# Shorter start and end of the grouped-conv pipeline: first chunk loaded in pieces, parameter setup split by consumer, w2 placement moved to the hardware DMA queues, last chunk stored per tile

A Trainium2 kernel in raw Bass, reviewed for correctness before it was run.

## The reference

~~~python
import numpy as np
import jax
import jax.numpy as jnp
def _softmax(x, axis=-1):
    return jax.nn.softmax(x, axis=axis)
def _gelu(x):
    return jax.nn.gelu(x, approximate=True)
def _silu(x):
    return jax.nn.silu(x)
def _sigmoid(x):
    return jax.nn.sigmoid(x)
def _layernorm(x, axis=-1, eps=1e-5):
    m = jnp.mean(x, axis=axis, keepdims=True)
    v = jnp.var(x, axis=axis, keepdims=True)
    return (x - m) / jnp.sqrt(v + eps)
def _scatter_add(tgt, idx, src, axis=0):
    return tgt.at[idx].add(src)
def _segment_sum(src, seg, n):
    return jax.ops.segment_sum(src, seg, n)
kernel_name = 'mk_conv_seq_d1_conv_nhwc512_499dba'
def setup_inputs(seed: int = 0):
    np.random.seed(seed)
    _w = jnp.asarray
    def _rec_inputs():
        import jax
        import jax.numpy as jnp
        _gk = jax.random.key(seed)
        x = -8.268e-05 + 0.9999 * jax.random.normal(jax.random.fold_in(_gk, 1), (32, 56, 56, 512), jnp.float32)
        return x
    x = _rec_inputs()
    def _L0_conv_setup():
        import jax, jax.numpy as jnp
        import numpy as np
        EPS = 0.001
        G = 8
        def bn(x, gamma, beta, mean, var):
            return gamma * (x - mean) * jax.lax.rsqrt(var + EPS) + beta
        def group_conv1x1(x, w, b):
            n, h, wd, c = x.shape
            g = w.shape[0]
            xg = x.reshape(n, h, wd, g, c // g)
            y = jnp.einsum('nhwgc,gcd->nhwgd', xg, w)
            return y.reshape(n, h, wd, -1) + b
        def channel_shuffle(x, g):
            n, h, w, c = x.shape
            return x.reshape(n, h, w, g, c // g).transpose(0, 1, 2, 4, 3).reshape(n, h, w, c)
        def depthwise3x3(x, w, b):
            c = x.shape[-1]
            y = jax.lax.conv_general_dilated(x, w, window_strides=(1, 1), padding='SAME', dimension_numbers=('NHWC', 'HWIO', 'NHWC'), feature_group_count=c)
            return y + b
        key = jax.random.key(seed)
        ks = jax.random.split(key, 4)
        N, H, W, C = (32, 56, 56, 512)
        B = C // 4
        d = {'x': jax.random.normal(ks[0], (N, H, W, C), jnp.float32), 'w1': jax.random.normal(ks[1], (G, C // G, B // G), jnp.float32) * 0.05, 'b1': jnp.zeros((B,), jnp.float32), 'dw_w': jax.random.normal(ks[2], (3, 3, 1, B), jnp.float32) * 0.05, 'dw_b': jnp.zeros((B,), jnp.float32), 'w2': jax.random.normal(ks[3], (G, B // G, C // G), jnp.float32) * 0.05, 'b2': jnp.zeros((C,), jnp.float32)}
        for i, ch in [(1, B), (2, B), (3, B), (4, C)]:
            d[f'bn{i}_g'] = jnp.ones((ch,), jnp.float32)
            d[f'bn{i}_b'] = jnp.zeros((ch,), jnp.float32)
            d[f'bn{i}_m'] = jnp.zeros((ch,), jnp.float32)
            d[f'bn{i}_v'] = jnp.ones((ch,), jnp.float32)
        return d
    _L0_conv_all = _L0_conv_setup()
    _L0_conv_in = {k: v for k, v in _L0_conv_all.items() if k in ('w1', 'b1', 'bn1_g', 'bn1_b', 'bn1_m', 'bn1_v', 'dw_w', 'dw_b', 'bn2_g', 'bn2_b', 'bn2_m', 'bn2_v', 'bn3_g', 'bn3_b', 'bn3_m', 'bn3_v', 'w2', 'b2', 'bn4_g', 'bn4_b', 'bn4_m', 'bn4_v', )}
    del _L0_conv_all
    return {
        "x": x,
        "L0_conv_w1": _L0_conv_in["w1"],
        "L0_conv_b1": _L0_conv_in["b1"],
        "L0_conv_bn1_g": _L0_conv_in["bn1_g"],
        "L0_conv_bn1_b": _L0_conv_in["bn1_b"],
        "L0_conv_bn1_m": _L0_conv_in["bn1_m"],
        "L0_conv_bn1_v": _L0_conv_in["bn1_v"],
        "L0_conv_dw_w": _L0_conv_in["dw_w"],
        "L0_conv_dw_b": _L0_conv_in["dw_b"],
        "L0_conv_bn2_g": _L0_conv_in["bn2_g"],
        "L0_conv_bn2_b": _L0_conv_in["bn2_b"],
        "L0_conv_bn2_m": _L0_conv_in["bn2_m"],
        "L0_conv_bn2_v": _L0_conv_in["bn2_v"],
        "L0_conv_bn3_g": _L0_conv_in["bn3_g"],
        "L0_conv_bn3_b": _L0_conv_in["bn3_b"],
        "L0_conv_bn3_m": _L0_conv_in["bn3_m"],
        "L0_conv_bn3_v": _L0_conv_in["bn3_v"],
        "L0_conv_w2": _L0_conv_in["w2"],
        "L0_conv_b2": _L0_conv_in["b2"],
        "L0_conv_bn4_g": _L0_conv_in["bn4_g"],
        "L0_conv_bn4_b": _L0_conv_in["bn4_b"],
        "L0_conv_bn4_m": _L0_conv_in["bn4_m"],
        "L0_conv_bn4_v": _L0_conv_in["bn4_v"],
    }
def reference(x, L0_conv_w1, L0_conv_b1, L0_conv_bn1_g, L0_conv_bn1_b, L0_conv_bn1_m, L0_conv_bn1_v, L0_conv_dw_w, L0_conv_dw_b, L0_conv_bn2_g, L0_conv_bn2_b, L0_conv_bn2_m, L0_conv_bn2_v, L0_conv_bn3_g, L0_conv_bn3_b, L0_conv_bn3_m, L0_conv_bn3_v, L0_conv_w2, L0_conv_b2, L0_conv_bn4_g, L0_conv_bn4_b, L0_conv_bn4_m, L0_conv_bn4_v):
    import jax
    import jax.numpy as jnp
    def _L0_conv_ref(x, w1, b1, bn1_g, bn1_b, bn1_m, bn1_v, dw_w, dw_b, bn2_g, bn2_b, bn2_m, bn2_v, bn3_g, bn3_b, bn3_m, bn3_v, w2, b2, bn4_g, bn4_b, bn4_m, bn4_v):
        import jax, jax.numpy as jnp
        import numpy as np
        EPS = 0.001
        G = 8
        def bn(x, gamma, beta, mean, var):
            return gamma * (x - mean) * jax.lax.rsqrt(var + EPS) + beta
        def group_conv1x1(x, w, b):
            n, h, wd, c = x.shape
            g = w.shape[0]
            xg = x.reshape(n, h, wd, g, c // g)
            y = jnp.einsum('nhwgc,gcd->nhwgd', xg, w)
            return y.reshape(n, h, wd, -1) + b
        def channel_shuffle(x, g):
            n, h, w, c = x.shape
            return x.reshape(n, h, w, g, c // g).transpose(0, 1, 2, 4, 3).reshape(n, h, w, c)
        def depthwise3x3(x, w, b):
            c = x.shape[-1]
            y = jax.lax.conv_general_dilated(x, w, window_strides=(1, 1), padding='SAME', dimension_numbers=('NHWC', 'HWIO', 'NHWC'), feature_group_count=c)
            return y + b
        h = group_conv1x1(x, w1, b1)
        h = jax.nn.relu(bn(h, bn1_g, bn1_b, bn1_m, bn1_v))
        h = channel_shuffle(h, G)
        h = bn(depthwise3x3(h, dw_w, dw_b), bn2_g, bn2_b, bn2_m, bn2_v)
        h = bn(h, bn3_g, bn3_b, bn3_m, bn3_v)
        h = bn(group_conv1x1(h, w2, b2), bn4_g, bn4_b, bn4_m, bn4_v)
        return jax.nn.relu(x + h)
    def _gn(v, G=32, eps=1e-5):
        B_, H_, W_, C_ = v.shape
        g = v.reshape(B_, H_, W_, G, C_ // G)
        m = jnp.mean(g, axis=(1, 2, 4), keepdims=True)
        s = jnp.var(g, axis=(1, 2, 4), keepdims=True)
        return ((g - m) / jnp.sqrt(s + eps)).reshape(v.shape)
    def _ln_c(v, eps=1e-6):
        m = jnp.mean(v, axis=-1, keepdims=True)
        s = jnp.var(v, axis=-1, keepdims=True)
        return (v - m) / jnp.sqrt(s + eps)
    def _ln_t(v, eps=1e-5):
        m = jnp.mean(v, axis=-1, keepdims=True)
        s = jnp.var(v, axis=-1, keepdims=True)
        return (v - m) / jnp.sqrt(s + eps)
    def _to_tokens(v):
        B_, H_, W_, C_ = v.shape
        return v.reshape(B_, H_ * W_, C_)
    def _from_tokens(t, like):
        return t.reshape(like.shape)
    x = _L0_conv_ref(x, L0_conv_w1, L0_conv_b1, L0_conv_bn1_g, L0_conv_bn1_b, L0_conv_bn1_m, L0_conv_bn1_v, L0_conv_dw_w, L0_conv_dw_b, L0_conv_bn2_g, L0_conv_bn2_b, L0_conv_bn2_m, L0_conv_bn2_v, L0_conv_bn3_g, L0_conv_bn3_b, L0_conv_bn3_m, L0_conv_bn3_v, L0_conv_w2, L0_conv_b2, L0_conv_bn4_g, L0_conv_bn4_b, L0_conv_bn4_m, L0_conv_bn4_v)
    return x
_drawn_inputs = setup_inputs
def setup_inputs(seed=0):
    import zlib
    import numpy as np
    out = dict(_drawn_inputs(seed))
    spreads = {'L0_conv_b1': (0.0, 0.8),
     'L0_conv_bn1_g': (1.0, 0.6),
     'L0_conv_bn1_b': (0.0, 0.8),
     'L0_conv_bn1_m': (0.0, 0.8),
     'L0_conv_bn1_v': (1.0, 0.6),
     'L0_conv_dw_b': (0.0, 0.373),
     'L0_conv_bn2_g': (1.0, 0.6),
     'L0_conv_bn2_b': (0.0, 0.349),
     'L0_conv_bn2_m': (0.0, 0.349),
     'L0_conv_bn2_v': (1.0, 0.6),
     'L0_conv_bn3_g': (1.0, 0.6),
     'L0_conv_bn3_b': (0.0, 0.461),
     'L0_conv_bn3_m': (0.0, 0.344),
     'L0_conv_bn3_v': (1.0, 0.6),
     'L0_conv_b2': (0.0, 0.1),
     'L0_conv_bn4_g': (1.0, 0.577),
     'L0_conv_bn4_b': (0.0, 0.1),
     'L0_conv_bn4_m': (0.0, 0.1),
     'L0_conv_bn4_v': (1.0, 0.6)}
    factors = {'L0_conv_w1': 6.776, 'L0_conv_dw_w': 5.215}
    for name, (base, spread) in spreads.items():
        noise = np.random.default_rng([zlib.crc32(name.encode()), seed]).standard_normal(out[name].shape)
        drawn = base * np.exp(spread * noise) if base else spread * noise
        out[name] = jnp.asarray(drawn.astype(out[name].dtype))
    for name, factor in factors.items():
        out[name] = (out[name] * factor).astype(out[name].dtype)
    return out
~~~

## The kernel before

This version passed the check below.

~~~python
import concourse.bass as bass
from concourse import mybir
from contextlib import ExitStack
FP32 = mybir.dt.float32
BF16 = mybir.dt.bfloat16
ALU = mybir.AluOpType
ACT = mybir.ActivationFunctionType
P = 128
N_IMG, H, W, C = 32, 56, 56, 512
GROUPS = 8
B = C // 4
KC = C // P
CIN, MID = C // GROUPS, B // GROUPS
EPS = 1e-3
TILES = 7
CHUNK = TILES * P
HALF_ROWS = CHUNK // W // 2
HALF = HALF_ROWS * W
HALVES_PER_IMAGE = H // HALF_ROWS
RING = 7
LOOPS = N_IMG * H * W // CHUNK // RING
LAG = 4
TAP_LAG = 2
FIRST_LOADS = 4
AHEAD = 2
T_BUFS, OUT_BANKS = 2, 3
T_GROUPS = [(0, 1), (2, 3), (4, 5), (6,)]
ACT_SEEDS = [2, 4, 6]
DVE_SEEDS = [t for t in range(TILES) if t not in ACT_SEEDS]
SIDE_TAPS = [(dr, dc) for dc in (-1, 1) for dr in (0, -1, 1)] + [(-1, 0), (1, 0)]
TAP0 = 0
DW_B, G2, B2, M2, V2, G3, B3, M3, V3, C1_B, G1, B1, M1, V1 = range(9, 23)
N_PAR = 23
O_B, O_G4, O_B4, O_M4, O_V4 = range(5)
def tap_column(dr, dc):
    return TAP0 + 3 * (dr + 1) + dc + 1
def row_groups(i):
    groups = []
    for image in range(RING * CHUNK // W // H):
        top, bottom = image * H, (image + 1) * H
        def ready(rows):
            return bottom if rows >= bottom else max(top, rows - 1)
        lo, hi = ready(2 * HALF_ROWS * i), ready(2 * HALF_ROWS * (i + 1))
        if hi > lo:
            groups.append((lo, hi))
    return groups
GROUP_ROWS = [g for i in range(RING) for g in row_groups(i)]
GROUPS_BEFORE = [sum(len(row_groups(j)) for j in range(i)) for i in range(RING + 1)]
def rows_of(x3, lo, hi, dc):
    return x3[:, lo * W:hi * W].rearrange("p (r c) -> p r c", c=W)[:, :, max(0, dc):W + min(0, dc)]
def build(nc, x, w1, w2, par_mid, par_out, out):
    x_c = x.rearrange("(t p) c -> p t c", p=P)
    out_c = out.rearrange("(t p) c -> p t c", p=P)
    ctx = ExitStack()
    with ctx:
        def sb(name, shape):
            return ctx.enter_context(nc.sbuf_tensor(name, shape, FP32))
        def pb(name, banks=1):
            return ctx.enter_context(nc.psum_tensor(name, [P, banks * C], FP32))
        def sem(name):
            return ctx.enter_context(nc.semaphore(name))
        x_sb = sb("x_sb", [P, RING, TILES, C])
        xT = sb("xT", [P, KC, CHUNK])
        r_sb = sb("r_sb", [P, RING * CHUNK])
        s_sb = sb("s_sb", [P, RING * CHUNK])
        w1_sb = sb("w1_sb", [P, KC, 2 * MID])
        w2_sb = sb("w2_sb", [P, C])
        par = sb("par", [P, N_PAR])
        po = sb("po", [P, 5, C])
        bias_sb = sb("bias_sb", [P, C])
        ident = sb("ident", [P, P])
        bias3 = ctx.enter_context(nc.sbuf_tensor("bias3", [P, C], BF16))
        part = ctx.enter_context(nc.sbuf_tensor("part", [P, 3, C], BF16))
        ones = ctx.enter_context(nc.sbuf_tensor("ones", [P, P], BF16))
        beta_b = sb("beta_b", [P, P])
        tmp = sb("tmp", [P, 16])
        newton = sb("newton", [P, C])
        sq_in, sq_out = sb("sq_in", [P, 3 + C]), sb("sq_out", [P, 3 + C])
        t_ps = [pb(f"t_ps{i}", 2) for i in range(T_BUFS)]
        o_ps = [pb(f"o_ps{i}") for i in range(OUT_BANKS)]
        c_ps = pb("c_ps")
        loaded = [sem(f"loaded{i}") for i in range(RING)]
        stored = [sem(f"stored{i}") for i in range(RING)]
        mid_in, w1_in, w2_in, out_in = sem("mid_in"), sem("w1_in"), sem("w2_in"), sem("out_in")
        zeroed = sem("zeroed")
        ident_done = sem("ident_done")
        sqrt_in, sqrt_done = sem("sqrt_in"), sem("sqrt_done")
        prep = sem("prep")
        weights_ready = sem("weights_ready")
        banks_written = sem("banks_written")
        setup_done = sem("setup_done")
        t_done = sem("t_done")
        xt_ready = sem("xt_ready")
        c1_done = sem("c1_done")
        r_ready = sem("r_ready")
        s_begun = sem("s_begun")
        tapped = sem("tapped")
        seeded_dve = sem("seeded_dve")
        seeded_act = sem("seeded_act")
        c2_done = sem("c2_done")
        out_ready = sem("out_ready")
        block = ctx.enter_context(nc.Block())
        def wait(eng, s, count):
            if not (isinstance(count, int) and count <= 0):
                eng.wait_ge(s, count)
        def out_bank(i, t):
            return (TILES * (i % RING) + t) % OUT_BANKS
        def before_in_bank(i, t):
            return next(d for d in range(1, 2 * OUT_BANKS)
                        if out_bank(i + (t - d) // TILES, (t - d) % TILES) == out_bank(i, t))
        def steps(eng, step):
            for i in range(RING):
                step(0, i)
            with eng.Fori(1, LOOPS) as loop:
                for i in range(RING):
                    step(loop, i)
            for i in range(LAG):
                step(LOOPS, i)
        def chunk_exists(loop, i, lag):
            return not isinstance(loop, int) or 0 <= RING * loop + i - lag < RING * LOOPS
        @block.sync
        def _(sp):
            def load(loop, i):
                g = loop * RING + i
                sp.dma_start(x_sb[:, i % RING], x_c[:, bass.ds(g * TILES, TILES), :]).then_inc(loaded[i % RING], 16)
            for i in range(FIRST_LOADS):
                load(0, i)
            def step(loop, i):
                if chunk_exists(loop, i, LAG):
                    g = loop * RING + i - LAG
                    sp.wait_ge(out_ready, (g + 1) * TILES)
                    slot = (i - LAG) % RING
                    sp.dma_start(out_c[:, bass.ds(g * TILES, TILES), :], x_sb[:, slot]).then_inc(stored[slot], 16)
                if chunk_exists(loop, i, -AHEAD) and not (isinstance(loop, int) and RING * loop + i + AHEAD < FIRST_LOADS):
                    ahead = i + AHEAD
                    slot = ahead % RING
                    g = loop * RING + ahead
                    wait(sp, stored[slot], 16 * (loop + ahead // RING))
                    sp.dma_start(x_sb[:, slot], x_c[:, bass.ds(g * TILES, TILES), :]).then_inc(loaded[slot], 16)
            for i in range(RING):
                step(0, i)
            with sp.Fori(1, LOOPS - 1) as loop:
                for i in range(RING):
                    step(loop, i)
            for i in range(RING + LAG):
                step(LOOPS - 1 + i // RING, i % RING)
            for slot in range(RING):
                sp.wait_ge(stored[slot], 16 * LOOPS)
        @block.gpsimd
        def _(pool):
            def place_w2():
                for j in range(MID):
                    pool.dma_start(w2_sb[j:j + MID * (GROUPS - 1) + 1:MID, CIN * (j // 2):CIN * (j // 2 + 1)],
                                   w2[j // 2, GROUPS * (j % 2):GROUPS * (j % 2 + 1), :]).then_inc(w2_in, 16)
            pool.memset(w1_sb[:, :, :], 0.0).then_inc(zeroed, 1)
            pool.memset(w2_sb[:, :], 0.0).then_inc(zeroed, 1)
            pool.memset(ident[:, :], 0.0).then_inc(ident_done, 1)
            pool.wait_ge(ident_done, 1)
            pool.affine_select(out=ident[:, :], in_=ident[:, :], compare_op=ALU.not_equal, fill=1.0, base=0,
                               pattern=[[-1, P]], channel_multiplier=1).then_inc(ident_done, 1)
            pool.wait_ge(zeroed, 2)
            place_w2()
        @block.scalar
        def _(act):
            act.dma_start(par[:, :], par_mid).then_inc(mid_in, 16)
            act.dma_start(po[:, :, :].rearrange("p k c -> p (k c)"),
                          par_out.rearrange("(a k) c -> a (k c)", a=1).broadcast_to([P, 5 * C])).then_inc(out_in, 16)
            act.wait_ge(zeroed, 2)
            w1_g = w1.rearrange("(k e) c m -> e c k m", e=2)
            for e in range(2):
                act.dma_start(w1_sb[e * CIN:(e + 1) * CIN, :, e * MID:(e + 1) * MID], w1_g[e]).then_inc(w1_in, 16)
            act.wait_ge(sqrt_in, 1)
            nc.scalar.activation(sq_out[:, :], sq_in[:, :], ACT.Sqrt).then_inc(sqrt_done, 1)
            act.wait_ge(weights_ready, 1)
            def copy_xt(loop, i, k):
                act.wait_ge(t_done, (loop * RING + i) * len(T_GROUPS) + k + 1)
                tiles = T_GROUPS[k]
                lo, hi = tiles[0] * P, (tiles[-1] + 1) * P
                nc.scalar.copy(xT[:, :, lo:hi].rearrange("p k (t m) -> p t k m", m=P),
                               t_ps[k % T_BUFS][:, 0:len(tiles) * C].rearrange("p (t k m) -> p t k m", k=KC, m=P))\
                    .then_inc(xt_ready, 1)
            def relu_r(loop, i, e):
                act.wait_ge(c1_done, (loop * RING + i) * 2 + e + 1)
                at = ((2 * i + e) % (2 * RING)) * HALF
                nc.scalar.activation(r_sb[:, at:at + HALF], c_ps[:, 0:HALF], ACT.Relu, bias=tmp[:, 15:16],
                                     scale=tmp[:, 14:15]).then_inc(r_ready, 1)
            def centre_tap(loop, i, k):
                act.wait_ge(r_ready, (loop * RING + i) * 2 + 2)
                lo, hi = row_groups(i % RING)[k]
                nc.scalar.activation(s_sb[:, lo * W:hi * W], r_sb[:, lo * W:hi * W], ACT.Copy,
                                     scale=par[:, tap_column(0, 0):tap_column(0, 0) + 1]).then_inc(s_begun, 1)
            def seed(loop, i, t):
                wait(act, out_ready, (loop * RING + i) * TILES + t - before_in_bank(i, t) + 1)
                nc.scalar.copy(o_ps[out_bank(i, t)][:, :], x_sb[:, i % RING, t]).then_inc(seeded_act, 1)
            def relu_out(loop, i, t):
                act.wait_ge(c2_done, (loop * RING + i) * TILES + t + 1)
                nc.scalar.activation(x_sb[:, i % RING, t], o_ps[out_bank(i, t)][:, :], ACT.Relu).then_inc(out_ready, 1)
            def step(loop, i):
                for t in range(TILES):
                    if t % 2 == 0 and chunk_exists(loop, i, 0):
                        copy_xt(loop, i, t // 2)
                    if chunk_exists(loop, i, LAG):
                        if t + 2 in ACT_SEEDS:
                            seed(loop, i - LAG, t + 2)
                        relu_out(loop, i - LAG, t)
                    if t == 0 and chunk_exists(loop, i, 1):
                        relu_r(loop, i - 1, 1)
                    if t in (1, 3) and chunk_exists(loop, i, 1) and t // 2 < len(row_groups((i - 1) % RING)):
                        centre_tap(loop, i - 1, t // 2)
                    if t == 4 and chunk_exists(loop, i, 0):
                        relu_r(loop, i, 0)
            steps(act, step)
        @block.vector
        def _(dve):
            count = [0]
            def then(ins):
                count[0] += 1
                ins.then_inc(prep, 1)
                dve.wait_ge(prep, count[0])
            def col(c):
                return par[:, c:c + 1]
            def tcol(c):
                return tmp[:, c:c + 1]
            dve.wait_ge(mid_in, 16)
            for k, v in enumerate((V1, V2, V3)):
                then(nc.vector.tensor_scalar(sq_in[:, k:k + 1], col(v), EPS, None, ALU.add))
            dve.wait_ge(out_in, 16)
            nc.vector.tensor_scalar(sq_in[:, 3:3 + C], po[:, O_V4, :], EPS, None, ALU.add).then_inc(sqrt_in, 1)
            dve.wait_ge(sqrt_done, 1)
            then(nc.vector.reciprocal(sq_out[:, :], sq_out[:, :]))
            full = [(sq_in[:, 0:3], sq_out[:, 0:3], newton[:, 0:3]), (sq_in[:, 3:3 + C], sq_out[:, 3:3 + C], newton[:, :])]
            for _ in range(2):
                for v, y, n in full:
                    then(nc.vector.tensor_tensor(n, y, y, ALU.mult))
                    then(nc.vector.tensor_tensor(n, n, v, ALU.mult))
                    then(nc.vector.tensor_scalar(n, n, -0.5, 1.5, ALU.mult, ALU.add))
                    then(nc.vector.tensor_tensor(y, y, n, ALU.mult))
            inv1, inv2, inv3, inv4 = sq_out[:, 0:1], sq_out[:, 1:2], sq_out[:, 2:3], sq_out[:, 3:3 + C]
            then(nc.vector.tensor_tensor(tcol(14), col(G1), inv1, ALU.mult))
            then(nc.vector.tensor_tensor(tcol(0), col(C1_B), col(M1), ALU.subtract))
            then(nc.vector.scalar_tensor_tensor(tcol(15), tcol(0), tcol(14), col(B1), ALU.mult, ALU.add))
            then(nc.vector.tensor_tensor(tcol(1), col(G2), inv2, ALU.mult))
            then(nc.vector.tensor_tensor(tcol(2), col(G3), inv3, ALU.mult))
            then(nc.vector.tensor_tensor(tcol(3), tcol(1), tcol(2), ALU.mult))
            then(nc.vector.tensor_tensor(tcol(4), col(DW_B), col(M2), ALU.subtract))
            then(nc.vector.scalar_tensor_tensor(tcol(5), tcol(4), tcol(1), col(B2), ALU.mult, ALU.add))
            then(nc.vector.tensor_tensor(tcol(6), tcol(5), col(M3), ALU.subtract))
            then(nc.vector.scalar_tensor_tensor(tcol(7), tcol(6), tcol(2), col(B3), ALU.mult, ALU.add))
            then(nc.vector.tensor_scalar(par[:, TAP0:TAP0 + 9], par[:, TAP0:TAP0 + 9], tcol(3), None, ALU.mult))
            then(nc.vector.tensor_tensor(newton[:, :], po[:, O_G4, :], inv4, ALU.mult))
            dve.wait_ge(w2_in, 16 * MID)
            then(nc.vector.tensor_tensor(w2_sb[:, :], w2_sb[:, :], newton[:, :], ALU.mult))
            then(nc.vector.tensor_tensor(bias_sb[:, :], po[:, O_B, :], po[:, O_M4, :], ALU.subtract))
            then(nc.vector.tensor_tensor(bias_sb[:, :], bias_sb[:, :], newton[:, :], ALU.mult))
            then(nc.vector.tensor_tensor(bias_sb[:, :], bias_sb[:, :], po[:, O_B4, :], ALU.add))
            then(nc.vector.memset(beta_b[:, :], 1.0))
            then(nc.vector.memset(ones[:, :], 1.0))
            then(nc.vector.memset(bias3[:, :], 0.0))
            nc.vector.tensor_scalar(beta_b[:, :], beta_b[:, :], tcol(7), None, ALU.mult).then_inc(weights_ready, 1)
            dve.wait_ge(banks_written, OUT_BANKS)
            then(nc.vector.tensor_tensor(bias_sb[:, :], bias_sb[:, :], o_ps[0][:, :], ALU.add))
            then(nc.vector.tensor_copy(newton[:, :], bias_sb[:, :]))
            for k in range(3):
                then(nc.vector.tensor_copy(part[:, k], newton[:, :]))
                then(nc.vector.tensor_tensor(newton[:, :], newton[:, :], part[:, k], ALU.subtract))
            for k in range(3):
                nc.vector.tensor_copy(bias3[32 * k:32 * k + 1, :], part[32 * k:32 * k + 1, k]).then_inc(setup_done, 1)
            def seed(loop, i, t):
                before = (loop * RING + i) * TILES + t - before_in_bank(i, t)
                wait(dve, out_ready, before + 1)
                nc.vector.tensor_tensor(o_ps[out_bank(i, t)][:, :], x_sb[:, i % RING, t], bias_sb[:, :],
                                        ALU.add).then_inc(seeded_dve, 1)
            def tap(loop, i, group, k):
                lo, hi = row_groups(i % RING)[group]
                dr, dc = SIDE_TAPS[k]
                n = loop * len(GROUP_ROWS) + GROUPS_BEFORE[i % RING] + (i // RING) * len(GROUP_ROWS) + group
                if k == 0:
                    dve.wait_ge(s_begun, n + 1)
                else:
                    wait_tap(loop, i, group, k)
                a, b = lo, hi
                if dr == -1 and lo % H == 0:
                    a = lo + 1
                if dr == 1 and hi % H == 0:
                    b = hi - 1
                dst = rows_of(s_sb, a, b, -dc)
                nc.vector.scalar_tensor_tensor(dst, rows_of(r_sb, a + dr, b + dr, dc),
                                               par[:, tap_column(dr, dc):tap_column(dr, dc) + 1], dst,
                                               ALU.mult, ALU.add).then_inc(tapped, 1)
            def wait_tap(loop, i, group, k):
                groups = len(row_groups(i % RING))
                done = (loop * len(GROUP_ROWS) + (i // RING) * len(GROUP_ROWS) + GROUPS_BEFORE[i % RING]) * len(SIDE_TAPS)
                dve.wait_ge(tapped, done + (k - 1) * groups + group + 1)
            def step(loop, i):
                work = []
                if chunk_exists(loop, i, TAP_LAG):
                    work = [(group, k) for k in range(len(SIDE_TAPS))
                            for group in range(len(row_groups((i - TAP_LAG) % RING)))]
                for t in range(TILES):
                    if chunk_exists(loop, i, LAG) and t in DVE_SEEDS:
                        seed(loop, i - LAG, t)
                    for group, k in work[t * len(work) // TILES:(t + 1) * len(work) // TILES]:
                        tap(loop, i - TAP_LAG, group, k)
            steps(dve, step)
        @block.tensor
        def _(pe):
            pe.wait_ge(ident_done, 2)
            def write_banks():
                pe.wait_ge(weights_ready, 1)
                for bank in o_ps:
                    nc.tensor.matmul(bank[:, :], beta_b[:, :], w2_sb[:, :], start=True, stop=True).then_inc(banks_written, 1)
                pe.wait_ge(setup_done, 3)
            def transpose_tiles(loop, i, k):
                if k == 0:
                    pe.wait_ge(loaded[i % RING], 16 * (loop + 1))
                wait(pe, xt_ready, (loop * RING + i) * len(T_GROUPS) + k - T_BUFS + 1)
                for m, t in enumerate(T_GROUPS[k]):
                    for b in range(KC):
                        last = nc.tensor.transpose(t_ps[k % T_BUFS][:, (m * KC + b) * P:(m * KC + b + 1) * P],
                                                   x_sb[:, i % RING, t, b * P:(b + 1) * P], ident[:, :])
                last.then_inc(t_done, 1)
            def conv1(loop, i, e):
                if isinstance(loop, int) and loop == 0 and i == 0 and e == 0:
                    pe.wait_ge(w1_in, 32)
                n = (loop * RING + i) * 2 + e
                pe.wait_ge(xt_ready, (loop * RING + i) * len(T_GROUPS) + (len(T_GROUPS) if e else 2))
                wait(pe, r_ready, n)
                for k in range(KC):
                    last = nc.tensor.matmul(c_ps[2 * MID * k:2 * MID * (k + 1), 0:HALF], w1_sb[:, k],
                                            xT[:, k, e * HALF:(e + 1) * HALF], start=True, stop=True)
                last.then_inc(c1_done, 1)
            def conv2(loop, i, t):
                n = loop * RING + i
                if t == 0:
                    j = i % RING
                    last_row = 2 * HALF_ROWS * (j + 1)
                    groups = next(m + 1 for m, (lo, hi) in enumerate(GROUP_ROWS) if hi >= last_row)
                    groups = next(c for c in GROUPS_BEFORE if c >= groups)
                    pe.wait_ge(tapped, ((loop + i // RING) * len(GROUP_ROWS) + groups) * len(SIDE_TAPS))
                at = (i % RING) * CHUNK + t * P
                if t in ACT_SEEDS:
                    pe.wait_ge(seeded_act, n * len(ACT_SEEDS) + ACT_SEEDS.index(t) + 1)
                    nc.tensor.matmul(o_ps[out_bank(i, t)][:, :], ones[:, :], bias3[:, :], start=False, stop=False,
                                     skip_group_check=True)
                else:
                    pe.wait_ge(seeded_dve, n * len(DVE_SEEDS) + DVE_SEEDS.index(t) + 1)
                nc.tensor.matmul(o_ps[out_bank(i, t)][:, :], s_sb[:, at:at + P], w2_sb[:, :], start=False, stop=True,
                                 skip_group_check=True).then_inc(c2_done, 1)
            def step(loop, i):
                if isinstance(loop, int) and loop == 0 and i == 2:
                    write_banks()
                for t in range(TILES):
                    if t % 2 == 0 and chunk_exists(loop, i, 0):
                        transpose_tiles(loop, i, t // 2)
                    if chunk_exists(loop, i, LAG):
                        conv2(loop, i - LAG, t)
                    if t == 0 and chunk_exists(loop, i, 1):
                        conv1(loop, i - 1, 1)
                    if t == 4 and chunk_exists(loop, i, 0):
                        conv1(loop, i, 0)
            steps(pe, step)
INPUTS = ["x", "L0_conv_w1", "L0_conv_w2", "par_mid", "par_out"]
def kernel(x, L0_conv_w1, L0_conv_b1, L0_conv_bn1_g, L0_conv_bn1_b, L0_conv_bn1_m, L0_conv_bn1_v, L0_conv_dw_w,
           L0_conv_dw_b, L0_conv_bn2_g, L0_conv_bn2_b, L0_conv_bn2_m, L0_conv_bn2_v, L0_conv_bn3_g, L0_conv_bn3_b,
           L0_conv_bn3_m, L0_conv_bn3_v, L0_conv_w2, L0_conv_b2, L0_conv_bn4_g, L0_conv_bn4_b, L0_conv_bn4_m,
           L0_conv_bn4_v):
    import numpy as np
    from concourse import bacc
    from concourse.bass_utils import run_bass_kernel_spmd
    shuffled = [np.asarray(a).reshape(-1, B) for a in (
        L0_conv_dw_w, L0_conv_dw_b, L0_conv_bn2_g, L0_conv_bn2_b, L0_conv_bn2_m, L0_conv_bn2_v,
        L0_conv_bn3_g, L0_conv_bn3_b, L0_conv_bn3_m, L0_conv_bn3_v)]
    plain = [np.asarray(a).reshape(1, B) for a in (
        L0_conv_b1, L0_conv_bn1_g, L0_conv_bn1_b, L0_conv_bn1_m, L0_conv_bn1_v)]
    after = np.concatenate(shuffled)
    after = after.reshape(-1, MID, GROUPS).transpose(0, 2, 1).reshape(-1, B)
    par_mid = np.ascontiguousarray(np.concatenate([after] + plain).T)
    par_out = np.stack([np.asarray(a) for a in (
        L0_conv_b2, L0_conv_bn4_g, L0_conv_bn4_b, L0_conv_bn4_m, L0_conv_bn4_v)])
    arrays = {
        "x": np.ascontiguousarray(np.asarray(x).reshape(N_IMG * H * W, C)),
        "L0_conv_w1": np.ascontiguousarray(L0_conv_w1),
        "L0_conv_w2": np.ascontiguousarray(L0_conv_w2),
        "par_mid": par_mid,
        "par_out": par_out,
    }
    nc = bacc.Bacc("TRN2", target_bir_lowering=False, num_devices=1)
    args = [nc.dram_tensor(name, arrays[name].shape, FP32, kind="ExternalInput").ap() for name in INPUTS]
    out = nc.dram_tensor("out", (N_IMG * H * W, C), FP32, kind="ExternalOutput").ap()
    build(nc, *args, out)
    result = run_bass_kernel_spmd(nc, [arrays], core_ids=[0])
    return result.results[0]["out"].reshape(N_IMG, H, W, C)
~~~

## The change

The change shortens the head and tail of a pipeline whose steady state is already tuned. Chunk 0 arrives in four pieces so that the transposes can start on the first two tiles. The block-diagonal placement of w2 is shared between the SP and ACT queues. The setup publishes BN1 and the folded depthwise taps through `bn1_ready` and `taps_ready` as soon as each is known, so ACT no longer waits for all the weights. On SP each step now issues its load before its store, and the last chunk is stored tile by tile as the ReLUs finish.

~~~diff
--- before.py
+++ after.py
@@ -79,14 +79,18 @@
         t_ps = [pb(f"t_ps{i}", 2) for i in range(T_BUFS)]
         o_ps = [pb(f"o_ps{i}") for i in range(OUT_BANKS)]
         c_ps = pb("c_ps")
         loaded = [sem(f"loaded{i}") for i in range(RING)]
+        first_loaded = [sem(f"first_loaded{k}") for k in range(len(T_GROUPS))]
+        last_stored = [sem(f"last_stored{t}") for t in range(TILES)]
         stored = [sem(f"stored{i}") for i in range(RING)]
         mid_in, w1_in, w2_in, out_in = sem("mid_in"), sem("w1_in"), sem("w2_in"), sem("out_in")
         zeroed = sem("zeroed")
         ident_done = sem("ident_done")
         sqrt_in, sqrt_done = sem("sqrt_in"), sem("sqrt_done")
         prep = sem("prep")
+        taps_ready = sem("taps_ready")
+        bn1_ready = sem("bn1_ready")
         weights_ready = sem("weights_ready")
         banks_written = sem("banks_written")
         setup_done = sem("setup_done")
         t_done = sem("t_done")
@@ -102,8 +106,12 @@
         block = ctx.enter_context(nc.Block())
         def wait(eng, s, count):
             if not (isinstance(count, int) and count <= 0):
                 eng.wait_ge(s, count)
+        def place_w2(eng, js):
+            for j in js:
+                eng.dma_start(w2_sb[j:j + MID * (GROUPS - 1) + 1:MID, CIN * (j // 2):CIN * (j // 2 + 1)],
+                              w2[j // 2, GROUPS * (j % 2):GROUPS * (j % 2 + 1), :]).then_inc(w2_in, 16)
         def out_bank(i, t):
             return (TILES * (i % RING) + t) % OUT_BANKS
         def before_in_bank(i, t):
             return next(d for d in range(1, 2 * OUT_BANKS)
@@ -119,48 +127,51 @@
         def chunk_exists(loop, i, lag):
             return not isinstance(loop, int) or 0 <= RING * loop + i - lag < RING * LOOPS
         @block.sync
         def _(sp):
+            for k, tiles in enumerate(T_GROUPS):
+                sp.dma_start(x_sb[:, 0, tiles[0]:tiles[-1] + 1], x_c[:, tiles[0]:tiles[-1] + 1, :])\
+                    .then_inc(first_loaded[k], 16)
+            sp.wait_ge(zeroed, 2)
+            place_w2(sp, range(0, MID // 2))
+            for i in range(1, FIRST_LOADS):
+                sp.dma_start(x_sb[:, i], x_c[:, i * TILES:(i + 1) * TILES, :]).then_inc(loaded[i], 16)
             def load(loop, i):
                 g = loop * RING + i
+                wait(sp, stored[i % RING], 16 * (loop + i // RING))
                 sp.dma_start(x_sb[:, i % RING], x_c[:, bass.ds(g * TILES, TILES), :]).then_inc(loaded[i % RING], 16)
-            for i in range(FIRST_LOADS):
-                load(0, i)
+            def store(loop, i):
+                g = loop * RING + i
+                sp.wait_ge(out_ready, (g + 1) * TILES)
+                sp.dma_start(out_c[:, bass.ds(g * TILES, TILES), :], x_sb[:, i % RING]).then_inc(stored[i % RING], 16)
             def step(loop, i):
+                if chunk_exists(loop, i, -AHEAD) and not (isinstance(loop, int) and RING * loop + i + AHEAD < FIRST_LOADS):
+                    load(loop, i + AHEAD)
                 if chunk_exists(loop, i, LAG):
-                    g = loop * RING + i - LAG
-                    sp.wait_ge(out_ready, (g + 1) * TILES)
-                    slot = (i - LAG) % RING
-                    sp.dma_start(out_c[:, bass.ds(g * TILES, TILES), :], x_sb[:, slot]).then_inc(stored[slot], 16)
-                if chunk_exists(loop, i, -AHEAD) and not (isinstance(loop, int) and RING * loop + i + AHEAD < FIRST_LOADS):
-                    ahead = i + AHEAD
-                    slot = ahead % RING
-                    g = loop * RING + ahead
-                    wait(sp, stored[slot], 16 * (loop + ahead // RING))
-                    sp.dma_start(x_sb[:, slot], x_c[:, bass.ds(g * TILES, TILES), :]).then_inc(loaded[slot], 16)
+                    store(loop, i - LAG)
             for i in range(RING):
                 step(0, i)
             with sp.Fori(1, LOOPS - 1) as loop:
                 for i in range(RING):
                     step(loop, i)
-            for i in range(RING + LAG):
+            for i in range(RING + LAG - 1):
                 step(LOOPS - 1 + i // RING, i % RING)
+            for t in range(TILES):
+                n = (LOOPS * RING - 1) * TILES + t
+                sp.wait_ge(out_ready, n + 1)
+                sp.dma_start(out_c[:, n:n + 1, :], x_sb[:, RING - 1, t:t + 1]).then_inc(last_stored[t], 16)
             for slot in range(RING):
-                sp.wait_ge(stored[slot], 16 * LOOPS)
+                sp.wait_ge(stored[slot], 16 * (LOOPS - (slot == RING - 1)))
+            for t in range(TILES):
+                sp.wait_ge(last_stored[t], 16)
         @block.gpsimd
         def _(pool):
-            def place_w2():
-                for j in range(MID):
-                    pool.dma_start(w2_sb[j:j + MID * (GROUPS - 1) + 1:MID, CIN * (j // 2):CIN * (j // 2 + 1)],
-                                   w2[j // 2, GROUPS * (j % 2):GROUPS * (j % 2 + 1), :]).then_inc(w2_in, 16)
             pool.memset(w1_sb[:, :, :], 0.0).then_inc(zeroed, 1)
             pool.memset(w2_sb[:, :], 0.0).then_inc(zeroed, 1)
             pool.memset(ident[:, :], 0.0).then_inc(ident_done, 1)
             pool.wait_ge(ident_done, 1)
             pool.affine_select(out=ident[:, :], in_=ident[:, :], compare_op=ALU.not_equal, fill=1.0, base=0,
                                pattern=[[-1, P]], channel_multiplier=1).then_inc(ident_done, 1)
-            pool.wait_ge(zeroed, 2)
-            place_w2()
         @block.scalar
         def _(act):
             act.dma_start(par[:, :], par_mid).then_inc(mid_in, 16)
             act.dma_start(po[:, :, :].rearrange("p k c -> p (k c)"),
@@ -168,24 +179,29 @@
             act.wait_ge(zeroed, 2)
             w1_g = w1.rearrange("(k e) c m -> e c k m", e=2)
             for e in range(2):
                 act.dma_start(w1_sb[e * CIN:(e + 1) * CIN, :, e * MID:(e + 1) * MID], w1_g[e]).then_inc(w1_in, 16)
-            act.wait_ge(sqrt_in, 1)
-            nc.scalar.activation(sq_out[:, :], sq_in[:, :], ACT.Sqrt).then_inc(sqrt_done, 1)
-            act.wait_ge(weights_ready, 1)
+            place_w2(act, range(MID // 2, MID))
+            for k, (lo, hi) in enumerate(((0, 3), (3, 3 + C))):
+                act.wait_ge(sqrt_in, k + 1)
+                nc.scalar.activation(sq_out[:, lo:hi], sq_in[:, lo:hi], ACT.Sqrt).then_inc(sqrt_done, 1)
             def copy_xt(loop, i, k):
                 act.wait_ge(t_done, (loop * RING + i) * len(T_GROUPS) + k + 1)
                 tiles = T_GROUPS[k]
                 lo, hi = tiles[0] * P, (tiles[-1] + 1) * P
                 nc.scalar.copy(xT[:, :, lo:hi].rearrange("p k (t m) -> p t k m", m=P),
                                t_ps[k % T_BUFS][:, 0:len(tiles) * C].rearrange("p (t k m) -> p t k m", k=KC, m=P))\
                     .then_inc(xt_ready, 1)
             def relu_r(loop, i, e):
+                if isinstance(loop, int) and loop == 0 and i == 0 and e == 0:
+                    act.wait_ge(bn1_ready, 1)
                 act.wait_ge(c1_done, (loop * RING + i) * 2 + e + 1)
                 at = ((2 * i + e) % (2 * RING)) * HALF
                 nc.scalar.activation(r_sb[:, at:at + HALF], c_ps[:, 0:HALF], ACT.Relu, bias=tmp[:, 15:16],
                                      scale=tmp[:, 14:15]).then_inc(r_ready, 1)
             def centre_tap(loop, i, k):
+                if isinstance(loop, int) and loop == 0 and i == 0:
+                    act.wait_ge(taps_ready, 1)
                 act.wait_ge(r_ready, (loop * RING + i) * 2 + 2)
                 lo, hi = row_groups(i % RING)[k]
                 nc.scalar.activation(s_sb[:, lo * W:hi * W], r_sb[:, lo * W:hi * W], ACT.Copy,
                                      scale=par[:, tap_column(0, 0):tap_column(0, 0) + 1]).then_inc(s_begun, 1)
@@ -221,33 +237,37 @@
                 return par[:, c:c + 1]
             def tcol(c):
                 return tmp[:, c:c + 1]
             dve.wait_ge(mid_in, 16)
-            for k, v in enumerate((V1, V2, V3)):
-                then(nc.vector.tensor_scalar(sq_in[:, k:k + 1], col(v), EPS, None, ALU.add))
-            dve.wait_ge(out_in, 16)
-            nc.vector.tensor_scalar(sq_in[:, 3:3 + C], po[:, O_V4, :], EPS, None, ALU.add).then_inc(sqrt_in, 1)
-            dve.wait_ge(sqrt_done, 1)
-            then(nc.vector.reciprocal(sq_out[:, :], sq_out[:, :]))
-            full = [(sq_in[:, 0:3], sq_out[:, 0:3], newton[:, 0:3]), (sq_in[:, 3:3 + C], sq_out[:, 3:3 + C], newton[:, :])]
-            for _ in range(2):
-                for v, y, n in full:
+            def inverse_sd(lo, hi, k):
+                dve.wait_ge(sqrt_done, k)
+                v, y, n = sq_in[:, lo:hi], sq_out[:, lo:hi], newton[:, 0:hi - lo]
+                then(nc.vector.reciprocal(y, y))
+                for _ in range(2):
                     then(nc.vector.tensor_tensor(n, y, y, ALU.mult))
                     then(nc.vector.tensor_tensor(n, n, v, ALU.mult))
                     then(nc.vector.tensor_scalar(n, n, -0.5, 1.5, ALU.mult, ALU.add))
                     then(nc.vector.tensor_tensor(y, y, n, ALU.mult))
+            for k, v in enumerate((V1, V2)):
+                then(nc.vector.tensor_scalar(sq_in[:, k:k + 1], col(v), EPS, None, ALU.add))
+            nc.vector.tensor_scalar(sq_in[:, 2:3], col(V3), EPS, None, ALU.add).then_inc(sqrt_in, 1)
+            dve.wait_ge(out_in, 16)
+            nc.vector.tensor_scalar(sq_in[:, 3:3 + C], po[:, O_V4, :], EPS, None, ALU.add).then_inc(sqrt_in, 1)
+            inverse_sd(0, 3, 1)
             inv1, inv2, inv3, inv4 = sq_out[:, 0:1], sq_out[:, 1:2], sq_out[:, 2:3], sq_out[:, 3:3 + C]
             then(nc.vector.tensor_tensor(tcol(14), col(G1), inv1, ALU.mult))
             then(nc.vector.tensor_tensor(tcol(0), col(C1_B), col(M1), ALU.subtract))
-            then(nc.vector.scalar_tensor_tensor(tcol(15), tcol(0), tcol(14), col(B1), ALU.mult, ALU.add))
+            nc.vector.scalar_tensor_tensor(tcol(15), tcol(0), tcol(14), col(B1), ALU.mult, ALU.add).then_inc(bn1_ready, 1)
             then(nc.vector.tensor_tensor(tcol(1), col(G2), inv2, ALU.mult))
             then(nc.vector.tensor_tensor(tcol(2), col(G3), inv3, ALU.mult))
             then(nc.vector.tensor_tensor(tcol(3), tcol(1), tcol(2), ALU.mult))
             then(nc.vector.tensor_tensor(tcol(4), col(DW_B), col(M2), ALU.subtract))
             then(nc.vector.scalar_tensor_tensor(tcol(5), tcol(4), tcol(1), col(B2), ALU.mult, ALU.add))
             then(nc.vector.tensor_tensor(tcol(6), tcol(5), col(M3), ALU.subtract))
             then(nc.vector.scalar_tensor_tensor(tcol(7), tcol(6), tcol(2), col(B3), ALU.mult, ALU.add))
-            then(nc.vector.tensor_scalar(par[:, TAP0:TAP0 + 9], par[:, TAP0:TAP0 + 9], tcol(3), None, ALU.mult))
+            nc.vector.tensor_scalar(par[:, TAP0:TAP0 + 9], par[:, TAP0:TAP0 + 9], tcol(3), None, ALU.mult)\
+                .then_inc(taps_ready, 1)
+            inverse_sd(3, 3 + C, 2)
             then(nc.vector.tensor_tensor(newton[:, :], po[:, O_G4, :], inv4, ALU.mult))
             dve.wait_ge(w2_in, 16 * MID)
             then(nc.vector.tensor_tensor(w2_sb[:, :], w2_sb[:, :], newton[:, :], ALU.mult))
             then(nc.vector.tensor_tensor(bias_sb[:, :], po[:, O_B, :], po[:, O_M4, :], ALU.subtract))
@@ -264,8 +284,9 @@
                 then(nc.vector.tensor_copy(part[:, k], newton[:, :]))
                 then(nc.vector.tensor_tensor(newton[:, :], newton[:, :], part[:, k], ALU.subtract))
             for k in range(3):
                 nc.vector.tensor_copy(bias3[32 * k:32 * k + 1, :], part[32 * k:32 * k + 1, k]).then_inc(setup_done, 1)
+            dve.wait_ge(setup_done, 3)
             def seed(loop, i, t):
                 before = (loop * RING + i) * TILES + t - before_in_bank(i, t)
                 wait(dve, out_ready, before + 1)
                 nc.vector.tensor_tensor(o_ps[out_bank(i, t)][:, :], x_sb[:, i % RING, t], bias_sb[:, :],
@@ -310,10 +331,12 @@
                 for bank in o_ps:
                     nc.tensor.matmul(bank[:, :], beta_b[:, :], w2_sb[:, :], start=True, stop=True).then_inc(banks_written, 1)
                 pe.wait_ge(setup_done, 3)
             def transpose_tiles(loop, i, k):
-                if k == 0:
-                    pe.wait_ge(loaded[i % RING], 16 * (loop + 1))
+                if isinstance(loop, int) and loop == 0 and i == 0:
+                    pe.wait_ge(first_loaded[k], 16)
+                elif k == 0:
+                    pe.wait_ge(loaded[i % RING], 16 * (loop + 1 - (i % RING == 0)))
                 wait(pe, xt_ready, (loop * RING + i) * len(T_GROUPS) + k - T_BUFS + 1)
                 for m, t in enumerate(T_GROUPS[k]):
                     for b in range(KC):
                         last = nc.tensor.transpose(t_ps[k % T_BUFS][:, (m * KC + b) * P:(m * KC + b + 1) * P],
~~~

## The check

The check is the build for the chip, then a run in the instruction-level simulator with its race detector on. The run must end, and the outputs must be finite and agree with the reference within bounds. The ways it can end:

A. it passes
B. a data race: two accesses to the same memory (SBUF, PSUM or DRAM) that nothing orders, a PSUM bank conflict among them
C. a semaphore race: a wait that different increments can meet, or an increment or clear that is not ordered with a wait and can change what the wait sees
D. deadlock or hang: instructions wait on each other for ever, whether the build finds the cycle, the simulator stops, or the run times out
E. NaN or inf turns up in an output or on the way
F. wrong values: finite, but they differ from the reference by more than the check allows
G. a read of memory that was never written or still holds another tile's data, or an access out of bounds
H. the build refuses the kernel: no space, an operand or instruction that the hardware rules do not allow, or a check of the builder such as low-precision accumulation
I. the chip stops the program with an error

## The review, before the run

Constants: RING 7, LOOPS 16, 112 chunks, TILES 7, LAG 4, AHEAD 2.

**Removed `act.wait_ge(weights_ready, 1)` (highest risk).** ACT drew three orderings from it.
- `tmp[:, 14:16]`: column 14 goes through `then`, and column 15 carries `bn1_ready`. The first `relu_r` in program order is (0,0,0), at t == 4 of step 0, and it waits there.
- `par` taps: the scaling instruction carries `taps_ready`. The first `centre_tap` is chunk 0 in step 1, called with i == 0, and it waits. DVE reads these columns itself in `tap`, and is ordered by taps_ready → ACT → `s_begun` → DVE.
- `o_ps` against ACT seeds: the first ACT seed comes in step 4, after `copy_xt(0,4,0)` waits `t_done` ≥ 17. PE produces that after `write_banks` and `setup_done` ≥ 3, which follow DVE's read of `o_ps[0]`. Safe.

**Split square root.** DVE makes both `sqrt_in` increments in order. Columns 0 and 1 are complete through `prep` before column 2's increment. ACT may write `sq_out[:, 3:515]` while DVE works on `sq_out[:, 0:3]`; the columns are disjoint. `inverse_sd(3, 3 + C, 2)` waits for the second `sqrt_done`. Reuse of `newton` is fenced by `then`. The arithmetic is unchanged.

**w2.** Both queues write after `zeroed` ≥ 2. There are 8 + 8 DMAs of 16 each, so 256 = `16 * MID`. The wait needs every increment, so their order is irrelevant. Partitions j, j+16, …, j+112 step only in dim 0. The move to HWDGE needs no cast or accumulate.

**Chunk 0.** `T_GROUPS` covers tiles 0–6 once, and PE waits `first_loaded[k]` before each group. DVE's seeds of chunk 0 come after its chunk 0 taps, which depend on both halves of conv1 and so on all four pieces. ACT's seeds come after chunk 4's `t_done`.

**`loaded[0]` count.** It now starts with chunk 7. PE waits `16 * (loop + 1 - (i % RING == 0))`, which is 16 at loop 1 and 240 at loop 15. The loads are chunks 7 to 105, fifteen in all. Other slots keep 16·(loop+1). The Python bool in a symbolic expression is unusual but is an int.

**SP order.** At step c the load of chunk c+2 waits for the store of c−5, issued at step c−1. The store of c−4 then needs ACT step c, which needs chunk c, loaded at SP step c−2. No cycle. At the start, step 2 loads chunk 4, step 4 loads 6 and stores 0, and step 5 loads 7 after `stored[0]` ≥ 16. The slot's seeds and ReLUs are ordered through `out_ready` and then the store.

**Tail.** `range(RING + LAG - 1)` gives steps 105–114: loads 107–111 and stores 101–110. Chunk 111 is slot 6, tiles 777–783, waiting `out_ready` 778–784. `stored[6]` gets 15 stores, matching `LOOPS - (slot == RING - 1)`. The seven `last_stored` waits each match one DMA.

**Setup deadlock.** PE blocks in step 2 on `weights_ready`. DVE needs only `sqrt_done`, `w2_in`, `mid_in` and `out_in`, all produced by ACT's preamble or by SP before its first store. DVE then needs `banks_written`, which PE writes before it waits `setup_done`. PE steps 0–1 need `r_ready`, hence `bn1_ready`, which DVE reaches without PE. No cycle.

**DVE without `then`.** The columns written by the BN1 and tap instructions are not touched by later setup instructions. The new `dve.wait_ge(setup_done, 3)` closes the `bias3` copies.

**PSUM and space.** Banks stay 4 + 3 + 1 = 8. SBUF is unchanged, and 13 semaphores are added to about 36.

Least trusted: the early start of ACT, because one removed wait covered several buffers. Each was traced to a replacement above.

Chances: A 89, B 4, C 2, D 2, E 0.5, F 0.5, G 0.5, H 1, I 0.5.

Forecast: A.

## The result

The version passed the check.

## Why

The pass says that the build, the race detector and the comparison found nothing. The reasons below come from the code. No run with a part left out is shown, so every slip named here is not run.

**The removed `act.wait_ge(weights_ready, 1)`.** For ACT that wait had covered the first two things below. It did not cover the third: `write_banks` and DVE's read of `o_ps[0]` come after the `weights_ready` increment in both versions.
- BN1 scale and bias: column 14 of `tmp` is finished through `then`. Column 15 is the instruction that ends in `.then_inc(bn1_ready, 1)`, and the first `relu_r` waits for it. Had the increment sat on the column 14 product, the bias could have been read while unwritten.
- Depthwise taps: the scaling of `par[:, TAP0:TAP0 + 9]` increments `taps_ready`, which the first `centre_tap` waits for. DVE's side taps read the same columns. They are ordered through ACT, because the first tap waits on `s_begun`.
- Output banks: ACT's first seed comes in step 4, after `copy_xt(0, 4, 0)` waits for `t_done` ≥ 17. PE issues that transpose after `write_banks`, which ends in `pe.wait_ge(setup_done, 3)`. DVE's read of `o_ps[0]` lies before that. In both versions this order comes from `LAG` and PE's program order, with no wait of its own, so a seed issued before step 2 would not have had it.

**SP issues the load before the store.** Step c loads chunk c+2 into the slot of chunk c−5, and that chunk's store was issued in step c−1. The queue therefore never waits for a store that comes later in its own code. With `AHEAD = 3` the load would need the store of chunk c−4, which stands after it in the same step, and SP would wait for itself. The old order allowed that value.

**Counts at the head.** Chunk 0 now increments `first_loaded[k]`, so `loaded[0]` starts with chunk 7. PE's wait subtracts one for slot 0: 16 in loop 1 and 240 in loop 15, for 15 loads. Keeping `16 * (loop + 1)` would have asked for 32 after chunk 7. The second 16 belongs to chunk 14, whose load waits for chunk 7's store, so the program would have hung.

**Counts at the tail.** `range(RING + LAG - 1)` ends at step 114, which stores chunk 110. Chunk 111 goes out as tiles 777 to 783, each after `out_ready` ≥ 778 to 784. Slot 6 gets 15 ordinary stores, and its final wait is 16 * 15. A plain `16 * LOOPS` would have waited for ever.

**w2 and the split square root.** Both queues write w2 after `zeroed` ≥ 2, and DVE waits for the full 256 on `w2_in`, so the order of completion does not matter. The two Sqrt calls use disjoint columns and separate counts. `inverse_sd` waits for 1 and then 2, and its instructions on the shared `newton` are fenced by `then`.

**No cycle in setup.** PE stops in step 2 for `weights_ready`. DVE reaches that increment with inputs issued in ACT's preamble or by SP before its first store. PE then writes the banks DVE waits for before it waits for `setup_done` itself.

The evidence does not settle whether the head or tail became shorter. It also does not show whether the new `dve.wait_ge(setup_done, 3)` is needed: PE has its own wait, and no later DVE instruction touches `bias3` or `part`.

## On a chip

Timing is open, since nothing shown measures the saved start or end on a chip. The Trainium skill, "DMA: Bandwidth & Descriptors", says that only the full semaphore count means all data has landed; by the code, `w2_in` is waited for at its total and each new load or store semaphore at its full count, so the moved DMAs ask for no more than that.

## The review in hindsight

The forecast was right. The deciding step was to go through what ACT touches after the removed `weights_ready` wait, and to find for each buffer the line that orders it now. The bank ordering is the hard one, because it has no new semaphore and comes from `t_done` ≥ 17 after `write_banks`. The counts for `loaded[0]`, slot 6 and tiles 777 to 783 were worked out with numbers, and so was the distance between load and store on SP.

Two small flaws. It listed the output banks among the orderings ACT drew from `weights_ready`, but that increment comes before `write_banks` and DVE's read of `o_ps[0]`, so the old wait did not order them; `t_done` did so before the change as well. It also said that `dve.wait_ge(setup_done, 3)` "closes the `bias3` copies" without naming an access that needs it. The only later reader of `bias3` is PE, which already waited for `setup_done` before the change, so safety towards PE does not rest on that line.

## What to carry to other kernels

When a wait is removed, list every buffer and bank it had been ordering, and find for each the line that orders it now, including orderings that come only from program order and pipeline lag. When two steps of one queue are swapped, recompute which trip each wait depends on, so that the queue does not wait for something later in its own code. When the first or last trip moves to its own semaphores, recount the increments left on the old ones against every wait. Where several DMAs in flight together share one semaphore, an intermediate count does not tell which of them has landed, so check that each wait on it asks for their total.
